# A change to a kernel

A Trainium2 kernel in raw Bass. Each change is traced through the code before it is run; then its result is given, and at the end why.

## The inputs

The reference program's inputs, by name, type and shape:

~~~text
x: float32 [2, 1024, 256]
cond_1024: float32 [2, 256]
L0_cond_weight: float32 [1, 256, 256, 1]
L0_ffn_weight: float32 [256, 256]
L0_ffn_aux_weight1: float32 [256, 256]
L0_ffn_aux_weight2: float32 [256, 256]
L0_ffn_bias: float32 [256]
L1_cond_Wq1: float32 [256, 256]
L1_cond_bq1: float32 [256]
L1_cond_Wq2: float32 [256, 256]
L1_cond_bq2: float32 [256]
L1_cond_Wk1: float32 [256, 256]
L1_cond_bk1: float32 [256]
L1_cond_Wk2: float32 [256, 256]
L1_cond_bk2: float32 [256]
L1_cond_Wv: float32 [512, 256]
L1_cond_bv: float32 [256]
L1_cond_alpha: float32 []
L1_ffn_clip_x: float32 [1]
L1_ffn_clip_down: float32 [1]
L1_ffn_w_gate: float32 [704, 256]
L1_ffn_w_up: float32 [704, 256]
L1_ffn_w_down: float32 [256, 704]
~~~

## The kernel

This version passes the check below. Parts that the changes do not touch are left out, as marked.

~~~python
import math
from contextlib import ExitStack
import concourse.bass as bass
from concourse import mybir
P = 128
B, L, D, I = 2, 1024, 256, 704
DC = D // P
NQ = L // D
TOK = B * L
NT = TOK // P
TPB = L // P
# ... lines 12 to 17 stand in the diff
QMAX = 127.0
MAGIC = 1.5 * 2.0 ** 23
MIX_SCALE = 1.0 / math.sqrt(D)
ATT_SCALE = 1.0 / math.sqrt(D)
# ... lines 22 to 24 left out
I8 = mybir.dt.int8
ALU = mybir.AluOpType
ACT = mybir.ActivationFunctionType
# ... lines 28 to 54 stand in the diff
    ROWS_FIRST = 4
    WARM0 = 30
    AHEAD = 1
    def units_upto(u, on_pool):
        return sum((v in POOL_UNITS) == on_pool for v in range(u + 1))
    def sums(u):
        return 3 if u == 0 else 2 * (u + 1)
    pieces = [(0, 0, "dve", "pool"), (0, 1, "act", "act"), (0, 2, "dve", "pool"), (0, 3, "dve", "pool"),
              (0, 4, "act", "act"), (0, IF, "dve", "dve"),
              (1, 0, "dve", "pool"), (1, 1, "act", "act"), (1, 2, "dve", "pool"), (1, 3, "dve", "pool"),
              (1, 4, "act", "pool"), (1, IF, "dve", "pool"),
              (2, 0, "dve", "pool"), (2, 1, "act", "act"), (2, 2, "dve", "pool"), (2, 3, "dve", "pool"),
# ... lines 67 to 72 stand in the diff
        return sum(q[3] == engine for q in pieces[:pieces.index(piece) + 1])
    with ExitStack() as ctx:
        def sb(name, shape, dt, scope=ctx):
            return scope.enter_context(nc.sbuf_tensor(name, shape, dt))
        def sem(name):
            return ctx.enter_context(nc.semaphore(name))
        ident = sb("ident", [P, P], F32)
        identb = sb("identb", [P, P], BF16)
        ones = sb("ones", [P, P], F32)
        rows = sb("rows", [16, P], F32)
# ... lines 83 to 87 left out
        VW = D + 2
# ... lines 89 to 94 left out
        downT = sb("downT", [P, IC, D], BF16)
        on_s = sb("on_s", [P, 2, D], F32)
        ybc = on_s
        tcol = sb("tcol", [P, NT], F32)
        amax = sb("amax", [P, NT], F32)
# ... lines 100 to 104 left out
        spread = sb("spread", [P, P], F32)
        x1T = sb("x1T", [P, NH, DC, HALF], F32)
        with ExitStack() as scope:
# ... lines 108 to 115 stand in the diff
        outT = sb("outT", [P, DC, TOK], F32)
        with ExitStack() as scope:
            wl = sb("wl", [P, DC, D], F32, scope)
            wmix = sb("wmix", [P, B, DC, D], F32, scope)
# ... lines 120 to 129 left out
        with ExitStack() as scope:
            wgn = sb("wgn", [P, IC, D], F32, scope)
            wun = sb("wun", [P, IC, D], F32, scope)
            wdn = sb("wdn", [P, DC, I], F32, scope)
# ... lines 134 to 136 left out
        sb("hold_weights", [P, 2 * IC * D + DC * I + IC * D // 2], F32)
        with ExitStack() as scope:
            xh = sb("xh", [P, B, DC, NQ * D], F32R, scope)
# ... lines 140 to 154 stand in the diff
            hq = sb("hq", [P, IF, TOK], BF16, scope)
            hqr = sb("hqr", [P, L], BF16, scope)
            xq = sb("xq", [P, DC, TOK], BF16, scope)
            xi = sb("xi", [P, DC, TOK], I8, scope)
            hi8 = sb("hi8", [P, IF, TOK], I8, scope)
            hir = sb("hir", [P, L], I8, scope)
# ... lines 161 to 173 stand in the diff
        for name, n in (("ss", 4), ("s2", 4), ("rt", 4), ("r0", 4), ("t0", 4), ("dn", 4), ("ucol", 2), ("wbcol", 2),
                        ("q1", 4), ("prod", 4), ("bb", 2), ("bb0", 1), ("za", 2), ("zn", 2), ("ea", 2), ("se", 2),
                        ("re", 2), ("nap", 2), ("coef", 2), ("xs", 8), ("xsum", 4), ("vx", 4), ("vc", 4),
                        ("rcol", 4), ("ew", 2), ("sg", 2), ("sg127", 2), ("mx", 2), ("m2", 2), ("nb", 2), ("ls", 4),
# ... lines 178 to 182 left out
        def col(name, i=0, n=1):
            a = cs[name][0] + i
            return small[:, a:a + n]
        def flat(t):
            return t.rearrange("p a b -> p (a b)")
        ld_rows, ld_scal, ld_y, ld_mix = sem("ld_rows"), sem("ld_scal"), sem("ld_y"), sem("ld_mix")
        ld_x = [[sem(f"ld_x{b}{c}") for c in range(DC)] for b in range(B)]
        ld_a1, ld_a2, ld_wf = sem("ld_a1"), sem("ld_a2"), sem("ld_wf")
        ld_qk, ld_v, ld_q1, ld_ffn = sem("ld_qk"), sem("ld_v"), sem("ld_q1"), sem("ld_ffn")
        zeroed, ident_ready, ones_ready = sem("zeroed"), sem("ident_ready"), sem("ones_ready")
# ... lines 193 to 203 left out
        za_ready, ea_ready = sem("za_ready"), sem("ea_ready")
        wv_ready = sem("wv_ready")
        ct_ps, cth_ready, ctl_ready = sem("ct_ps"), sem("cth_ready"), sem("ctl_ready")
        xT_ps, h_ps, tanh_ready = sem("xT_ps"), sem("h_ps"), sem("tanh_ready")
        x1T_ready, x1h_ready, x1l_ready = sem("x1T_ready"), sem("x1h_ready"), sem("x1l_ready")
        q0_ps = sem("q0_ps")
        qh_ready, ql_ready = sem("qh_ready"), sem("ql_ready")
# ... lines 211 to 218 stand in the diff
        pool_step, dve_step = sem("pool_step"), sem("dve_step")
        am_ready, amT_ps = sem("am_ready"), sem("amT_ps")
# ... lines 221 to 237 left out
        def half(n):
            return slice((n % 2) * HALF, (n % 2 + 1) * HALF)
# ... lines 240 to 245 stand in the diff
            return full[:, i, s] if i < IF else short[:, s]
        def x_piece(t, n, c):
            return t[:, c, n * HALF:(n + 1) * HALF]
# ... lines 249 to 284 left out
        def _(act):
# ... lines 286 to 289 left out
            def copy(dst, src, ready):
                act.activation(dst, src, ACT.Copy).then_inc(ready, 1)
# ... lines 292 to 338 left out
            act.wait_ge(za_ready, 3)
            for b in range(B):
                act.activation(col("ea", b), col("za", b), ACT.Exp, bias=col("zn", b)).then_inc(ea_ready, 1)
            act.wait_ge(ld_scal, 48)
            act.activation(col("ew", 0, 2), scal[:, 1:3], ACT.Exp, scale=-1.0).then_inc(sige_ready, 1)
            layer0_out(1)
            mixed_hi(3)
            act.wait_ge(wv_ready, 2)
# ... lines 347 to 388 stand in the diff
                    if kind == "down":
                        act.activation(downT[:, :, c * P:(c + 1) * P],
                                       src[:, 0:IC * P].rearrange("p (i n) -> p i n", i=IC),
                                       ACT.Copy).then_inc(misc_used, 1)
# ... lines 393 to 423 stand in the diff
            copy(x_piece(xq, 0, 1), x_piece(xi, 0, 1), xq_act)
            act.wait_ge(xi_dve, 2)
            copy(x_piece(xq, 1, 0), x_piece(xi, 1, 0), xq_act)
            act.wait_ge(scales_ready, 1)
            def silu(u, s=slice(0, L)):
                act.activation(sil[:, u % 4, s], flat(ps[:, 4 * (u % 2):4 * (u % 2) + 2, :])[:, s], ACT.Silu,
                               scale=gus[:, units[u][0]:units[u][0] + 1]).then_inc(sil_ready, 1)
            def up_copy(u):
# ... lines 432 to 435 left out
                act.activation(upc[:, m % 2, :], flat(ps[:, 4 * (u % 2) + 2:4 * (u % 2) + 4, :]), ACT.Copy,
                               scale=gus[:, up_row:up_row + 1]).then_inc(upc_ready, 1)
# ... lines 438 to 454 left out
            for q in pieces:
                if q[2] == "act":
                    act.activation(piece_of(hi8, hir, q), piece_of(hid, hidr, q), ACT.Copy,
                                   scale=col("ih")).then_inc(rounded["act"], 1)
# ... lines 459 to 465 left out
        def _(dve):
            steps = [0]
            def link(ins):
                steps[0] += 1
                ins.then_inc(dve_step, 1)
                dve.wait_ge(dve_step, steps[0])
# ... lines 472 to 477 stand in the diff
                dve.tensor_tensor(wmix[:, k // DC, k % DC, :], wl[:, k % DC, :], ybc[:, k // DC, :],
                                  ALU.mult).then_inc(v_ready, 1)
            for k in range(1, B * DC, 2):
                dve.wait_ge(v_ready, B * DC)
                w = wmix[:, k // DC, k % DC, :]
                dve.scalar_tensor_tensor(out=outT[:, 0, k * D:(k + 1) * D], in0=w, scalar=1.0, in1=w, op0=ALU.mult,
                                         op1=ALU.mult, accum_out=col("ss", k)).then_inc(ss_ready, 1)
            dve.wait_ge(ss_ready, B * DC)
            dve.tensor_scalar(col("s2", 0, 4), col("ss", 0, 4), MIX_SCALE * MIX_SCALE, 1e-8, ALU.mult,
                              ALU.add).then_inc(s2_ready, 1)
# ... lines 488 to 494 left out
            for k in range(B * DC):
                w = wmix[:, k // DC, k % DC, :]
                dve.tensor_scalar(w, w, col("dn", k), None, ALU.mult).then_inc(w_ready, 1)
# ... lines 498 to 528 left out
            dve.tensor_copy(col("ucol", 0, 4), ps[:, 7, 0:4]).then_inc(vec_ready, 1)
# ... lines 530 to 568 left out
            def rank_one_vectors():
# ... lines 570 to 572 left out
                for b in range(B):
                    into = [col(v, 0, 4).rearrange("p (c b) -> p c b", b=B)[:, :, b] for v in ("vx", "vc")]
                    dve.tensor_scalar(into[0], col("xsum", b * DC, DC), col("nap", b), None,
                                      ALU.mult).then_inc(vxc_ready, 1)
                    dve.tensor_scalar(into[1], cols[:, C_COND + b * DC:C_COND + (b + 1) * DC], col("coef", b), None,
# ... lines 578 to 585 stand in the diff
            for c in range(DC):
                query_lo(0, c, ps[:, c, :])
            layer0_add(3)
# ... lines 589 to 619 stand in the diff
                wn, at_col, n = ((wgn, 0, IC // 2), (wun, IC, IC // 2), (wdn, 2 * IC, DC // 2))[k]
                s = slice(at_col + part * n, at_col + (part + 1) * n)
                link(dve.tensor_reduce(wmax[:, s], wn[:, part * n:(part + 1) * n, :], X_AXIS, ALU.max,
# ... lines 623 to 672 stand in the diff
            dve.reciprocal(col("ix"), col("sx")).then_inc(ix_ready, 1)
            dve.wait_ge(ix_ready, 1)
            def x_round(n, c):
                dve.tensor_scalar(x_piece(xi, n, c), x_piece(outT, n, c), col("ix"), None,
                                  ALU.mult).then_inc(xi_dve, 1)
# ... lines 678 to 682 left out
            dve.tensor_scalar(gus[:], wsc[:, 0:12], col("sx"), None, ALU.mult).then_inc(scales_ready, 1)
# ... lines 684 to 746 left out
        def _(pool):
# ... lines 748 to 756 left out
            def x_lo(b, c, ready):
                pool.wait_ge(xh_ready, DC * b + c + 1)
                pool.tensor_tensor(xl[:, b, c, :], xn[:, b, c, :], xh[:, b, c, :].bitcast(F32),
                                   ALU.subtract).then_inc(ready, 1)
            for m, (at_row, v) in enumerate(vectors):
                if m == ROWS_FIRST:
                    x_lo(0, 0, xl1_ready)
                pool.dma_start(rows[at_row:at_row + v.shape[0], :], v).then_inc(ld_rows, 16)
            for n, s in enumerate((alpha, clip_x, clip_down)):
                pool.dma_start(scal[:, n:n + 1],
                               s.rearrange("(a b) -> a b", a=1).broadcast_to([P, 1])).then_inc(ld_scal, 16)
            steps = [0]
            def link(ins):
                steps[0] += 1
                ins.then_inc(pool_step, 1)
                pool.wait_ge(pool_step, steps[0])
            def x1_lo(n):
                for c in range(DC):
                    pool.wait_ge(x1h_ready, n * DC + c + 1)
                    pool.tensor_tensor(x1l[:, n // 2, c, half(n)], x1T[:, n, c, :],
                                       x1h[:, n // 2, c, half(n)].bitcast(F32), ALU.subtract).then_inc(x1l_ready, 1)
            for c in range(DC):
# ... lines 779 to 789 stand in the diff
                    link(pool.tensor_scalar(w, w, MAGIC + QMAX, MAGIC - QMAX - 1.0, ALU.min, ALU.max))
# ... lines 791 to 796 stand in the diff
                pool.tensor_copy(x_piece(xq, n, c), x_piece(xi, n, c)).then_inc(xq_pool, 1)
            for m, u in enumerate(POOL_UNITS):
                pool.wait_ge(sil_ready, u + 2)
                pool.wait_ge(upc_ready, m + 1)
                pool.tensor_tensor(hidden(u), upc[:, m % 2, :], sil[:, u % 4, :], ALU.mult).then_inc(hid_pool, 1)
# ... lines 802 to 808 left out
        def _(pe):
            def square_T(bank, w):
                for i in range(DC):
                    for o in range(DC):
                        last = pe.transpose(ps[:, bank, i * D + o * P:i * D + (o + 1) * P], w[:, o, i * P:(i + 1) * P],
# ... lines 814 to 824 left out
            def three_passes(dst, operands, before=None):
                passes = [p for ah, al, bh, bl in operands for p in ((ah, bh), (ah, bl), (al, bh))]
                for n, (a, b) in enumerate(passes):
                    if before:
                        before(n)
                    last = pe.matmul(dst, a, b, start=(n == 0), stop=(n == len(passes) - 1))
                return last
# ... lines 832 to 921 left out
            def query(g, c, bank):
                b = g // 2
                pe.wait_ge(x1l_ready, DC * (g + 1))
# ... lines 925 to 927 left out
            pe.wait_ge(ctl_ready, DC * NH)
            pe.wait_ge(gl_ready, 1)
            for c in range(DC):
                query(0, c, c).then_inc(q0_ps, 1)
            x_T(3)
            project(3)
            def value(v, bank):
                b, t = v // TPB, slice((v % TPB) * P, (v % TPB + 1) * P)
                if v % 4 == 0:
# ... lines 937 to 1001 stand in the diff
                dst = ps[:, own_bank.get((kind, c), MISC), :].bitcast(BF16)
                for i in range(IC):
                    if k < 2:
                        m = P if i < IF else IREST
                        last = pe.transpose(dst[:, i * P:i * P + m], w8[k][0:m, i * D + c * P:i * D + (c + 1) * P],
                                            identb[0:m, 0:m])
                    elif i < IF:
                        last = pe.transpose(dst[:, i * P:(i + 1) * P], w8[k][:, c * I + i * P:c * I + (i + 1) * P],
                                            identb[:])
                    else:
                        pe.transpose(dst[:, i * P:(i + 1) * P], w8[k][:, (c + 1) * I - P:(c + 1) * I], identb[:])
                        last = pe.transpose(dst[0:IREST, i * P:(i + 1) * P], w8[k][:, (c + 1) * I - IREST:(c + 1) * I],
# ... lines 1014 to 1041 stand in the diff
                    for k in range(DC):
                        for n, (w, v) in enumerate(((wvf[:, DC + k, :], "vx"), (wvf[:, k, :], "vc"))):
# ... lines 1044 to 1071 stand in the diff
                for side in range(1 if i < IF else 2):
                    lo, m = (0, P) if i < IF else (side * IREST, IREST)
                    t = t0 + side * L + a * HALF
                    h = t // HALF
# ... lines 1076 to 1081 left out
                    for c in range(DC):
                        last = pe.matmul(ps[lo:lo + m, 4 * k + 2 * g + a, :], (gateT, upT)[g][:, c, i * P:i * P + m],
                                         xq[:, c, t:t + HALF], start=(c == 0), stop=(c == DC - 1))
                return last.then_inc(up_ps if g else gate_ps, 1)
            def up_read(u):
# ... lines 1087 to 1093 stand in the diff
                for u in range(2):
                    for g in range(2):
                        if u == 1 and g == 0 and a == 0:
                            pe.wait_ge(misc_used, misc_reads(misc_order[-1]))
                        ffn_half(u, g, a)
            def gate(u):
# ... lines 1100 to 1159 left out
def kernel(**inputs):
# ... lines 1161 to 1165 left out
    for name in INPUTS:
# ... lines 1167 to 1170 left out
        args.append(nc.dram_tensor(f"in_{name}", a.shape, mybir.dt.from_np(a.dtype), kind="ExternalInput").ap())
    args.append(nc.dram_tensor("result", (B, L, D), F32, kind="ExternalOutput").ap())
# ... lines 1173 to 1175 left out
~~~

## The check

Each version is built for the chip and then run in the instruction-level simulator with its race detector on. The run must end, and the outputs must be finite and agree with the reference within bounds. A version can fail by a data race, a semaphore race, a deadlock, NaN or inf, wrong values, a read of memory that it has not written, or a refusal by the build. The simulator fills memory that was never written with NaN and refuses most reads of bytes that still belong to an earlier tile.

## Change 1, to the kernel above

~~~diff
--- before.py
+++ after.py
@@ -12,6 +12,9 @@
 HALF = 512
 NH = TOK // HALF
 NG = NH
+QP = 256
+NP = TOK // QP
+PPB = L // QP
 IF = I // P
 IREST = I - IF * P
 IC = IF + 1
@@ -28,27 +31,23 @@
 X_AXIS = mybir.AxisListType.X
 assert 2 * IREST == P and DC == 2 and B == 2
 def misc_schedule():
-    extra = {}
+    after_scores = {}
     for g in range(1, NG):
         for c in range(DC):
-            extra[4 * (g - 1) + 1 + c] = [("query", g, c)]
-    extra[1].insert(0, ("rank", 0))
-    for j, v in ((3, 12), (4, 13), (7, 14), (8, 15)):
-        extra[j] = [("value", v)]
-    extra[11], extra[12], extra[13] = [("gate", 0)], [("gate", 1)], [("up", 0)]
-    order = []
-    for j in range(NT):
-        if j >= 3:
-            order.append(("out", j - 3))
-        order += extra.get(j, [])
-    order += [("out", NT - 3), ("out", NT - 2), ("out", NT - 1), ("down", 0), ("down", 1), ("up", 1)]
-    return extra, order
+            after_scores[2 * (g - 1) + c] = ("query", g, c)
+    after_attend = {4: ("gate", 0), 5: ("gate", 1), 6: ("up", 0)}
+    order = [("rank", 0), after_scores[0], after_scores[1]]
+    for g in range(2, NP):
+        order.append(("out", g - 2))
+        order += [t[g] for t in (after_scores, after_attend) if g in t]
+    at_end = [("up", 1), ("out", NP - 2), ("down", 0), ("down", 1), ("tile", 0), ("tile", 1)]
+    return after_scores, after_attend, at_end, order + at_end
 def build_block(nc, x, cond, mix_w, l0_w, l0_a1, l0_a2, l0_bias, wq1, bq1, wq2, bq2, wk1, bk1, wk2, bk2,
                 wv, bv, alpha, clip_x, clip_down, w_gate, w_up, w_down, out):
-    extra, misc_order = misc_schedule()
+    after_scores, after_attend, at_end, misc_order = misc_schedule()
     misc_at = {item: n for n, item in enumerate(misc_order)}
     def misc_reads(item):
-        return sum(i[0] not in ("query", "value", "rank") for i in misc_order[:misc_at[item] + 1])
+        return sum(i[0] not in ("query", "rank") for i in misc_order[:misc_at[item] + 1])
     units = [(i, tp * L) for tp in range(B) for i in range(IF)] + [(IF, 0)]
     NU = len(units)
     POOL_UNITS = [1, 3, 5, 7, 9]
@@ -67,6 +66,10 @@
               (2, 4, "act", "pool"),
               (3, 0, "dve", "pool"), (3, 1, "act", "act"), (3, 2, "dve", "pool"), (3, 3, "dve", "pool"),
               (3, 4, "act", "act")]
+    def low_half_on(g, k):
+        return "dve" if k == 3 or (g == NP - 1 and k > 0) else "pool"
+    def low_halves(g, k, engine):
+        return sum(low_half_on(i, j) == engine for i in range(g + 1) for j in range(4) if (i, j) <= (g, k))
     def rounded_upto(piece, engine):
         return sum(q[2] == engine for q in pieces[:pieces.index(piece) + 1])
     def widened_upto(piece, engine):
@@ -108,8 +111,8 @@
             xn = sb("xn", [P, B, DC, NQ * D], F32, scope)
         with ExitStack() as scope:
             yst = sb("yst", [P, NH, DC, HALF], F32, scope)
-        prob = sb("prob", [P, 2, L], F32)
-        pth = sb("pth", [P, 2, TPB, P], F32R)
+        prob = sb("prob", [P, TPB, QP], F32)
+        pth0 = sb("pth0", [P, TPB, QP], F32R)
         with ExitStack() as scope:
             cth = sb("cth", [P, 2, DC, HALF], F32R, scope)
             ctl = sb("ctl", [P, 2, DC, HALF], F32R, scope)
@@ -140,15 +143,19 @@
             xl = sb("xl", [P, B, DC, NQ * D], F32R, scope)
             x1h = sb("x1h", [P, B, DC, L], F32R, scope)
             x1l = sb("x1l", [P, B, DC, L], F32R, scope)
-            vh = sb("vh", [P, NT, D], F32R, scope)
-            vl = sb("vl", [P, NT, D], F32R, scope)
+            vh = sb("vh", [P, NT, VW], F32R, scope)
+            vl = sb("vl", [P, NT, VW], F32R, scope)
             with ExitStack() as inner:
                 wTh = sb("wTh", [P, B, DC, D], F32R, inner)
                 wTl = sb("wTl", [P, B, DC, D], F32R, inner)
                 mh = sb("mh", [P, DC, D], F32R, inner)
                 ml = sb("ml", [P, DC, D], F32R, inner)
             with ExitStack() as inner:
-                ptl = sb("ptl", [P, 2, TPB, P], F32R, inner)
+                ptl = sb("ptl", [P, 2, TPB, QP], F32R, inner)
+        pth = [pth0, xh[:, 1].rearrange("p c n -> p (c n)").rearrange("p (k q) -> p k q", k=TPB)]
+        maxima = downT.rearrange("p i d -> p (i d)").bitcast(F32)
+        kmax = maxima[:, 0:2 * QP].rearrange("p (h q) -> p h q", h=2)
+        qmax = maxima[:, 2 * QP:3 * QP]
         with ExitStack() as scope:
             hid = sb("hid", [P, IF, TOK], F32, scope)
             hidr = sb("hidr", [P, L], F32, scope)
@@ -161,13 +168,10 @@
             sil = sb("sil", [P, 4, L], F32, scope)
             upc = sb("upc", [P, 2, L], F32, scope)
         ps = ctx.enter_context(nc.psum_tensor("ps", [P, 8, HALF], F32))
-        MISC = 7
-        own_bank = {("out", NT - 1): 6, ("down", 0): 4, ("down", 1): 5, ("up", 1): 7}
-        def attended(j):
-            return ps[:, 6, (j % 2) * D:(j % 2 + 1) * D] if j < NT - 1 else ps[:, 3, 0:D]
-        def probT_bank(j, a):
-            return a + (4 if j < NT - 1 else 0)
-        EARLY_V = 12
+        MISC, MAXB = 7, 6
+        own_bank = {("up", 1): 1, ("down", 0): 2, ("down", 1): 3, ("tile", 0): MAXB, ("tile", 1): 0}
+        def value_bank(v):
+            return (6, 7, 4, 5)[v] if v < 4 else (5, 7, 4)[v % 3]
         AMAX_BANK, HMAX_BANK = 1, 5
         cs = {}
         at = 0
@@ -211,8 +215,9 @@
         v_ps, vh_ready, vl_ready = sem("v_ps"), sem("vh_ready"), sem("vl_ready")
         vxc_ready, rcol_ready = sem("vxc_ready"), sem("rcol_ready")
         misc_ps, misc_used = sem("misc_ps"), sem("misc_used")
-        s_ps, nb_ready, p_ready = sem("s_ps"), sem("nb_ready"), sem("p_ready")
-        t_ps, pth_ready, ptl_ready = sem("t_ps"), sem("pth_ready"), sem("ptl_ready")
+        s_ps, kmax_ready, kmaxT_ps = sem("s_ps"), sem("kmax_ready"), sem("kmaxT_ps")
+        top_ready, top_ps, d_ready, p_ready = sem("top_ready"), sem("top_ps"), sem("d_ready"), sem("p_ready")
+        pth_ready, ptl_ready = sem("pth_ready"), {e: sem(f"ptl_ready_{e}") for e in ("dve", "pool")}
         o_ps, o_ready = sem("o_ps"), sem("o_ready")
         sige_ready = sem("sige_ready")
         winv_ready, w8_ready = sem("winv_ready"), sem("w8_ready")
@@ -240,6 +245,10 @@
         def hidden(u):
             i, t = units[u]
             return hid[:, i, t:t + L] if i < IF else hidr[:]
+        def queries(t, g, k):
+            return t[:, 0, k, (g // 2) % 2 * HALF + g % 2 * QP:(g // 2) % 2 * HALF + (g % 2 + 1) * QP]
+        def query_group(t, g, c):
+            return t[:, 0, c, half(g)]
         def piece_of(full, short, piece):
             n, i = piece[:2]
             s = slice(n * HALF, (n + 1) * HALF)
@@ -347,42 +356,40 @@
             for c in range(DC):
                 copy(wvh[:, c, 0:D], wvf[:, DC + c, :], wv_ready)
             def query_hi(g, c, src):
-                act.activation(xh[:, g // 2, c, half(g)], src, ACT.Identity, bias=col("ucol", c)).then_inc(qh_ready, 1)
+                act.activation(query_group(xh, g, c), src, ACT.Identity, bias=col("ucol", c)).then_inc(qh_ready, 1)
             layer0_out(2)
             for c in range(DC):
                 act.wait_ge(q0_ps, c + 1)
                 query_hi(0, c, ps[:, c, :])
             layer0_out(3)
             def value_hi(v, bank):
-                copy(vh[:, v, :], ps[:, bank, 0:D], vh_ready)
-            def softmax(j):
-                act.wait_ge(nb_ready, j + 1)
-                if j >= 2:
-                    act.wait_ge(t_ps, 2 * (j - 1))
-                if j >= 4:
-                    act.wait_ge(o_ready, j - 3)
-                act.activation(prob[:, j % 2, :], ps[:, 2 * (j % 2):2 * (j % 2) + 2, :], ACT.Exp,
-                               bias=col("nb", j % 2), scale=ATT_SCALE,
-                               accum_out=col("ls", j % 4)).then_inc(p_ready, 1)
-            def probT_hi(j):
-                for a in range(2):
-                    act.wait_ge(t_ps, 2 * j + a + 1)
-                    if j >= 2:
-                        act.wait_ge(o_ps, j - 1)
-                    copy(pth[:, j % 2, a * 4:(a + 1) * 4, :], ps[:, probT_bank(j, a), :], pth_ready)
-            def out_hi(j):
-                act.wait_ge(misc_ps, misc_at[("out", j)] + 1)
+                copy(vh[:, v, 0:D], ps[:, bank, 0:D], vh_ready)
+            def softmax(g):
+                for k in range(4):
+                    act.wait_ge(d_ready, 4 * g + k + 1)
+                    act.activation(prob[:, 2 * k:2 * k + 2, :], prob[:, 2 * k:2 * k + 2, :], ACT.Exp,
+                                   scale=ATT_SCALE).then_inc(p_ready, 1)
+                    if k == 0 and g >= 2:
+                        act.wait_ge(o_ps, 2 * (g - 1))
+                    act.wait_ge(p_ready, 4 * g + k + 1)
+                    copy(pth[g % 2][:, 2 * k:2 * k + 2, :], prob[:, 2 * k:2 * k + 2, :], pth_ready)
+            def out_hi(item):
+                act.wait_ge(misc_ps, misc_at[item] + 1)
                 act.wait_ge(rcol_ready, DC)
+                kind, n = item
+                g, tiles = (n, 2) if kind == "out" else (NP - 1, 1)
+                at_token = g * QP + (0 if kind == "out" else n * P)
+                src = ps[:, own_bank.get(item, MISC), 0:tiles * D].rearrange("p (t c q) -> p t c q", t=tiles, c=DC)
                 for c in range(DC):
-                    ins = act.activation(outT[:, c, j * P:(j + 1) * P], ps[:, own_bank.get(("out", j), MISC), c * P:(c + 1) * P], ACT.Identity,
-                                         bias=col("rcol", c * B + j // TPB))
+                    ins = act.activation(outT[:, c, at_token:at_token + tiles * P].rearrange("p (t q) -> p t q", t=tiles),
+                                         src[:, :, c, :], ACT.Identity, bias=col("rcol", c * B + g // PPB))
                 ins.then_inc(misc_used, 1)
             def extra_read(item):
                 act.wait_ge(misc_ps, misc_at[item] + 1)
                 if item[0] == "query":
                     query_hi(item[1], item[2], ps[:, MISC, :])
-                elif item[0] == "value":
-                    value_hi(item[1], MISC)
+                elif item[0] in ("out", "tile"):
+                    out_hi(item)
                 else:
                     src = ps[:, own_bank.get(item, MISC), :].bitcast(BF16)
                     kind, c = item
@@ -393,31 +400,23 @@
                     else:
                         act.activation((gateT if kind == "gate" else upT)[:, c, :], src[:, 0:I],
                                        ACT.Copy).then_inc(misc_used, 1)
-            for v in range(EARLY_V):
-                if v == 4:
-                    softmax(0)
+            for v in range(NT):
                 act.wait_ge(v_ps, v + 1)
-                value_hi(v, 4 + (v + 2) % 4)
+                value_hi(v, value_bank(v))
+            extra_read(after_scores[0])
+            softmax(0)
+            extra_read(after_scores[1])
             softmax(1)
-            for j in range(1, NT):
-                if j >= 2:
-                    probT_hi(j - 2)
-                if j >= 3:
-                    out_hi(j - 3)
-                if j >= 2:
-                    softmax(j)
-                for item in extra.get(j, []):
-                    if item[0] != "rank":
-                        extra_read(item)
-            probT_hi(NT - 2)
-            probT_hi(NT - 1)
-            out_hi(NT - 3)
+            for g in range(2, NP):
+                extra_read(("out", g - 2))
+                if g in after_scores:
+                    extra_read(after_scores[g])
+                softmax(g)
+                if g in after_attend:
+                    extra_read(after_attend[g])
             act.activation(col("junk"), ones[:, 0:1], ACT.Silu)
-            for item in misc_order[misc_at[("out", NT - 2)]:]:
-                if item[0] == "out":
-                    out_hi(item[1])
-                else:
-                    extra_read(item)
+            for item in at_end:
+                extra_read(item)
             act.wait_ge(ix_ready, 1)
             act.activation(x_piece(xi, 0, 1), x_piece(outT, 0, 1), ACT.Copy, scale=col("ix")).then_inc(xi_act, 1)
             act.wait_ge(xi_act, 1)
@@ -472,6 +471,10 @@
             def low(dst, src, hi, ready):
                 dve.tensor_tensor(dst, src, hi.bitcast(F32), ALU.subtract).then_inc(ready, 1)
             dve.memset(ones[:], 1.0).then_inc(ones_ready, 1)
+            dve.wait_ge(ones_ready, 1)
+            pairs = ones[:, 0:2 * NT].rearrange("p (v n) -> p v n", n=2)
+            dve.tensor_copy(vh[:, :, D:VW], pairs).then_inc(ones_ready, 1)
+            dve.tensor_scalar(vl[:, :, D:VW], pairs, 0.0, None, ALU.mult).then_inc(ones_ready, 1)
             dve.wait_ge(ld_y, 16)
             dve.wait_ge(ld_mix, 16)
             for k in range(B * DC):
@@ -578,8 +581,8 @@
                                       ALU.mult).then_inc(vxc_ready, 1)
             def query_lo(g, c, src):
                 dve.wait_ge(qh_ready, g * DC + c + 1)
-                dve.scalar_tensor_tensor(out=xl[:, g // 2, c, half(g)], in0=src, scalar=col("ucol", c),
-                                         in1=xh[:, g // 2, c, half(g)].bitcast(F32), op0=ALU.add,
+                dve.scalar_tensor_tensor(out=query_group(xl, g, c), in0=src, scalar=col("ucol", c),
+                                         in1=query_group(xh, g, c).bitcast(F32), op0=ALU.add,
                                          op1=ALU.subtract).then_inc(ql_ready, 1)
             layer0_add(2)
             broadcast_softmax()
@@ -589,31 +592,50 @@
             def value_lo(v, bank):
                 dve.wait_ge(vh_ready, v + 1)
                 dve.tensor_scalar(tcol[:, v:v + 1], ps[:, bank, D:D + 1], col("bb0"), None, ALU.add)
-                low(vl[:, v, :], ps[:, bank, 0:D], vh[:, v, :], vl_ready)
-            def row_max(j):
-                dve.wait_ge(s_ps, j + 1)
-                if j >= 2:
-                    dve.wait_ge(p_ready, j - 1)
-                link(dve.tensor_reduce(col("mx", j % 2), flat(ps[:, 2 * (j % 2):2 * (j % 2) + 2, :]), X_AXIS, ALU.max))
-                link(dve.tensor_tensor(col("m2", j % 2), col("mx", j % 2), tcol[:, j:j + 1], ALU.add))
-                dve.tensor_scalar(col("nb", j % 2), col("m2", j % 2), tcol[:, j:j + 1], -ATT_SCALE, ALU.subtract,
-                                  ALU.mult).then_inc(nb_ready, 1)
-            def probT_lo(j):
-                for a in range(2):
-                    dve.wait_ge(pth_ready, 2 * j + a + 1)
-                    low(flat(ptl[:, j % 2, a * 4:(a + 1) * 4, :]), ps[:, probT_bank(j, a), :],
-                        flat(pth[:, j % 2, a * 4:(a + 1) * 4, :]), ptl_ready)
-            def attention_out(j):
-                dve.wait_ge(p_ready, j + 1)
-                link(dve.reciprocal(col("rl", j % 2), col("ls", j % 4)))
-                dve.wait_ge(o_ps, j + 1)
-                if j >= 2:
-                    dve.wait_ge(misc_ps, misc_at[("out", j - 2)] + 1)
-                dve.tensor_scalar(on_s[:, j % 2, :], attended(j), col("rl", j % 2), None,
-                                  ALU.mult).then_inc(o_ready, 1)
-            def out_max(j):
-                dve.wait_ge(misc_used, misc_reads(("out", j)))
-                dve.tensor_reduce(amax[:, j:j + 1], outT[:, :, j * P:(j + 1) * P], mybir.AxisListType.XY, ALU.max,
+                low(vl[:, v, 0:D], ps[:, bank, 0:D], vh[:, v, 0:D], vl_ready)
+            def key_max(g, h):
+                dve.wait_ge(s_ps, 2 * g + h + 1)
+                ins = dve.tensor_reduce(kmax[:, h, :], flat(ps[:, 2 * h:2 * h + 2, :]).rearrange("p (k q) -> p q k", k=4),
+                                        X_AXIS, ALU.max)
+                if h:
+                    link(ins)
+                    dve.tensor_tensor(kmax[:, 0, :], kmax[:, 0, :], kmax[:, 1, :], ALU.max).then_inc(kmax_ready, 1)
+            def query_max(g):
+                t = tcol[:, 2 * g:2 * g + 2]
+                dve.wait_ge(kmaxT_ps, g + 1)
+                link(dve.tensor_reduce(col("mx", 0, 2), ps[:, MAXB, 0:QP].rearrange("p (t k) -> p t k", t=2), X_AXIS,
+                                       ALU.max))
+                link(dve.tensor_tensor(col("m2", 0, 2), col("mx", 0, 2), t, ALU.add))
+                dve.tensor_tensor(col("nb", 0, 2), col("m2", 0, 2), t, ALU.subtract).then_inc(top_ready, 1)
+            def distances(g):
+                dve.wait_ge(top_ps, g + 1)
+                link(dve.tensor_copy(qmax, ps[:, MAXB, QP:2 * QP]))
+                for k in range(4):
+                    if g >= 1:
+                        e = low_half_on(g - 1, k)
+                        dve.wait_ge(ptl_ready[e], low_halves(g - 1, k, e))
+                    dve.tensor_tensor(prob[:, 2 * k:2 * k + 2, :], ps[:, k, :].rearrange("p (k q) -> p k q", k=2),
+                                      qmax.unsqueeze(1).broadcast_to([P, 2, QP]), ALU.subtract).then_inc(d_ready, 1)
+            def prob_lo(g):
+                for k in range(4):
+                    if low_half_on(g, k) == "dve":
+                        dve.wait_ge(pth_ready, 4 * g + k + 1)
+                        low(ptl[:, g % 2, 2 * k:2 * k + 2, :], prob[:, 2 * k:2 * k + 2, :],
+                            pth[g % 2][:, 2 * k:2 * k + 2, :], ptl_ready["dve"])
+            def attention_out(g, tiles=(0, 1)):
+                dve.wait_ge(o_ps, 2 * g + tiles[-1] + 1)
+                for t in tiles:
+                    link(dve.reciprocal(col("rl", t), ps[:, 4 + t, D:D + 1]))
+                if g >= 1:
+                    dve.wait_ge(misc_ps, misc_at[("out", g - 1)] + 1)
+                for t in tiles:
+                    dve.tensor_scalar(on_s[:, t, :], ps[:, 4 + t, 0:D], col("rl", t), None,
+                                      ALU.mult).then_inc(o_ready, 1)
+            def out_max(item):
+                kind, n = item
+                at_token, width, to = (n * QP, QP, n) if kind == "out" else ((NP - 1) * QP + n * P, P, NP - 1 + n)
+                dve.wait_ge(misc_used, misc_reads(item))
+                dve.tensor_reduce(amax[:, to:to + 1], outT[:, :, at_token:at_token + width], mybir.AxisListType.XY, ALU.max,
                                   apply_absolute_value=True).then_inc(am_ready, 1)
             def ffn_weight_scales(k, part):
                 dve.wait_ge(ld_ffn, 16 * 7)
@@ -623,50 +645,57 @@
                                        apply_absolute_value=True))
                 link(dve.tensor_scalar(wsc[:, s], wmax[:, s], 1.0 / QMAX, None, ALU.mult))
                 dve.reciprocal(winv[:, s], wsc[:, s]).then_inc(winv_ready, 1)
-            for v in range(EARLY_V):
-                value_lo(v, 4 + (v + 2) % 4)
-                if v == 3:
-                    dve.wait_ge(vl_ready, 2)
-                    row_max(0)
+            def extra_lo(item):
+                dve.wait_ge(misc_ps, misc_at[item] + 1)
+                query_lo(item[1], item[2], ps[:, MISC, :])
+            for v in range(NT):
+                if v == 4:
+                    key_max(0, 0)
+                    key_max(0, 1)
+                value_lo(v, value_bank(v))
                 if v == 7:
                     rank_one_vectors()
+                if v == 9:
+                    dve.wait_ge(vl_ready, 2)
+                    query_max(0)
             dve.wait_ge(misc_ps, misc_at[("rank", 0)] + 1)
             for c in range(DC):
                 dve.scalar_tensor_tensor(out=col("rcol", c * B, B), in0=col("coef", 0, 2),
                                          scalar=cols[:, C_BV + c:C_BV + c + 1],
                                          in1=ps[:, MISC, 2 * c:2 * c + 2],
                                          op0=ALU.mult, op1=ALU.add).then_inc(rcol_ready, 1)
-            row_max(1)
-            for j in range(1, NT):
-                items = [i for i in extra.get(j, []) if i[0] in ("query", "value")]
-                def extra_lo(item):
-                    dve.wait_ge(misc_ps, misc_at[item] + 1)
-                    if item[0] == "query":
-                        query_lo(item[1], item[2], ps[:, MISC, :])
-                    else:
-                        value_lo(item[1], MISC)
-                if j in (2, EARLY_V):
-                    dve.wait_ge(vl_ready, EARLY_V if j == 2 else NT)
-                if j >= 2:
-                    probT_lo(j - 2)
-                    row_max(j)
-                if j >= 3:
-                    out_max(j - 3)
-                if j >= 2:
-                    attention_out(j - 2)
-                for item in items:
-                    extra_lo(item)
-                if 3 <= j < 9:
-                    ffn_weight_scales((j - 3) // 2, (j - 3) % 2)
-            probT_lo(NT - 2)
-            probT_lo(NT - 1)
-            out_max(NT - 3)
-            attention_out(NT - 2)
-            attention_out(NT - 1)
-            out_max(NT - 2)
-            out_max(NT - 1)
-            dve.wait_ge(am_ready, NT)
-            dve.tensor_reduce(col("am"), amax[:], X_AXIS, ALU.max).then_inc(am_ready, 1)
+            distances(0)
+            extra_lo(after_scores[0])
+            key_max(1, 0)
+            prob_lo(0)
+            dve.wait_ge(vl_ready, NT)
+            for g in range(1, NP):
+                if g >= 2:
+                    key_max(g, 0)
+                key_max(g, 1)
+                if g in after_scores:
+                    extra_lo(after_scores[g])
+                query_max(g)
+                distances(g)
+                if g < NP - 1:
+                    attention_out(g - 1)
+                    prob_lo(g)
+                    if g >= 2:
+                        out_max(("out", g - 2))
+                    if g <= 3:
+                        ffn_weight_scales(g - 1, 0)
+                        ffn_weight_scales(g - 1, 1)
+                else:
+                    prob_lo(g)
+                    attention_out(g - 1)
+                    out_max(("out", g - 2))
+            attention_out(NP - 1, (0,))
+            out_max(("out", NP - 2))
+            attention_out(NP - 1, (1,))
+            for t in range(2):
+                out_max(("tile", t))
+            dve.wait_ge(am_ready, NP + 1)
+            dve.tensor_reduce(col("am"), amax[:, 0:NP + 1], X_AXIS, ALU.max).then_inc(am_ready, 1)
             dve.wait_ge(amT_ps, 1)
             link(dve.tensor_scalar(spread[:], ps[:, AMAX_BANK, 0:P], col("sg127", 0), None, ALU.mult, ALU.max,
                                    accum_out=col("sx")))
@@ -779,11 +808,12 @@
                 x_lo(1, c, xl1_ready)
             for n in range(NH):
                 x1_lo(n)
-            for k, wn in enumerate((wgn, wun, wdn)):
+            def ffn_weight(k, rows):
+                wn = (wgn, wun, wdn)[k]
                 pool.wait_ge(winv_ready, 2 * (k + 1))
                 if k == 1:
                     pool.wait_ge(w8_ready, IC)
-                for i in range(IC if k < 2 else DC):
+                for i in rows:
                     j = k * IC + i
                     w = wn[:, i, :]
                     link(pool.tensor_scalar(w, w, winv[:, j:j + 1], MAGIC, ALU.mult, ALU.add))
@@ -791,6 +821,19 @@
                     width = D if k < 2 else I
                     pool.tensor_scalar(w8[k][:, i * width:(i + 1) * width], w, -MAGIC, 1.0, ALU.add,
                                        ALU.mult).then_inc(w8_ready, 1)
+            def prob_lo(g):
+                for k in range(4):
+                    if low_half_on(g, k) == "pool":
+                        pool.wait_ge(pth_ready, 4 * g + k + 1)
+                        pool.tensor_tensor(ptl[:, g % 2, 2 * k:2 * k + 2, :], prob[:, 2 * k:2 * k + 2, :],
+                                           pth[g % 2][:, 2 * k:2 * k + 2, :].bitcast(F32),
+                                           ALU.subtract).then_inc(ptl_ready["pool"], 1)
+            for g in range(NP):
+                prob_lo(g)
+                if 1 <= g < NP - 1:
+                    k, part = (g - 1) // 2, (g - 1) % 2
+                    n = (IC if k < 2 else DC) // 2
+                    ffn_weight(k, range(part * n, (part + 1) * n))
             pool.wait_ge(ix_ready, 1)
             for m, (n, c) in enumerate([(1, 1)] + [(n, c) for n in range(2, NH) for c in range(DC)]):
                 pool.wait_ge(xi_dve, m + 3)
@@ -937,65 +980,73 @@
                     pe.wait_ge(x1l_ready, DC * (v // 4 + 1))
                 return three_passes(ps[:, bank, 0:VW], [(x1h[:, b, k, t], x1l[:, b, k, t], wvh[:, k, :], wvl[:, k, :])
                                                         for k in range(DC)])
-            def scores(j):
-                b, t = j // TPB, slice((j % TPB) * P, (j % TPB + 1) * P)
-                pe.wait_ge(ql_ready, DC * (j // 4 + 1))
-                if j == 0:
-                    pe.wait_ge(x1l_ready, DC * 2)
-                if j < 2:
+            def scores(g, midway=None):
+                b = g // PPB
+                pe.wait_ge(ql_ready, DC * (g // 2 + 1))
+                pe.wait_ge(x1l_ready, DC * 2 * (b + 1))
+                if g == 0:
                     pe.wait_ge(tanh_ready, DC * NH)
-                else:
-                    pe.wait_ge(p_ready, j - 1)
-                for a in range(2):
-                    s = slice(a * HALF, (a + 1) * HALF)
-                    last = three_passes(ps[:, 2 * (j % 2) + a, :],
-                                        [(xh[:, b, k, t], xl[:, b, k, t], x1h[:, b, k, s], x1l[:, b, k, s])
-                                         for k in range(DC)])
-                last.then_inc(s_ps, 1)
-            def prob_T(j):
-                pe.wait_ge(p_ready, j + 1)
-                for a in range(2):
-                    if j == 0:
-                        pe.wait_ge(vl_ready, EARLY_V)
-                    elif j < NT - 1:
-                        pe.wait_ge(ptl_ready, 2 * j + a - 1)
-                    for k in range(4):
-                        last = pe.transpose(ps[:, probT_bank(j, a), k * P:(k + 1) * P],
-                                            prob[:, j % 2, (4 * a + k) * P:(4 * a + k + 1) * P], ident[:])
-                    last.then_inc(t_ps, 1)
-            def attend(j):
-                b = j // TPB
-                if j >= 2:
-                    pe.wait_ge(o_ready, j - 1)
-                if j % TPB == 0:
-                    pe.wait_ge(vl_ready, max(TPB * (b + 1), EARLY_V))
-                pe.wait_ge(ptl_ready, 2 * j + 1)
-                def before(n):
-                    if n == 12:
-                        pe.wait_ge(ptl_ready, 2 * j + 2)
-                three_passes(attended(j),
-                             [(pth[:, j % 2, k, :], ptl[:, j % 2, k, :], vh[:, b * TPB + k, :], vl[:, b * TPB + k, :])
-                              for k in range(TPB)], before).then_inc(o_ps, 1)
+                for k in range(TPB):
+                    if g >= 1 and k % 2 == 0:
+                        pe.wait_ge(d_ready, 4 * (g - 1) + k // 2 + 1)
+                    if midway and k == 4:
+                        midway()
+                    t = slice(k * P, (k + 1) * P)
+                    last = three_passes(ps[:, k // 2, k % 2 * QP:(k % 2 + 1) * QP],
+                                        [(x1h[:, b, c, t], x1l[:, b, c, t], queries(xh, g, c), queries(xl, g, c))
+                                         for c in range(DC)])
+                    if k % 4 == 3:
+                        last.then_inc(s_ps, 1)
+            def key_max_T(g):
+                pe.wait_ge(kmax_ready, g + 1)
+                for t in range(2):
+                    last = pe.transpose(ps[:, MAXB, t * P:(t + 1) * P], kmax[:, 0, t * P:(t + 1) * P], ident[:])
+                last.then_inc(kmaxT_ps, 1)
+            def spread_top(g):
+                pe.wait_ge(top_ready, g + 1)
+                for t in range(2):
+                    last = pe.transpose(ps[:, MAXB, QP + t * P:QP + (t + 1) * P], col("nb", t).broadcast_to([P, P]),
+                                        ident[:])
+                last.then_inc(top_ps, 1)
+            def attend(g, also=None):
+                b = g // PPB
+                if g == 0:
+                    pe.wait_ge(vl_ready, NT)
+                    pe.wait_ge(ones_ready, 3)
+                for t in range(2):
+                    if g >= 1:
+                        pe.wait_ge(o_ready, 2 * (g - 1) + t + 1)
+                    def before(n):
+                        if t == 0 and n % 6 == 0:
+                            e = low_half_on(g, n // 6)
+                            pe.wait_ge(ptl_ready[e], low_halves(g, n // 6, e))
+                        if also and (t, n) in also:
+                            also[(t, n)]()
+                    q = slice(t * P, (t + 1) * P)
+                    three_passes(ps[:, 4 + t, 0:VW],
+                                 [(pth[g % 2][:, k, q], ptl[:, g % 2, k, q], vh[:, b * TPB + k, :], vl[:, b * TPB + k, :])
+                                  for k in range(TPB)], before).then_inc(o_ps, 1)
             def misc_turn(item):
                 if misc_at[item] == 0:
-                    pe.wait_ge(vl_ready, EARLY_V - 2)
+                    pe.wait_ge(vl_ready, NT)
                     return
                 kind, *at_ = [i for i in misc_order[:misc_at[item]] if i not in own_bank][-1]
                 if kind == "query":
                     pe.wait_ge(ql_ready, DC * at_[0] + at_[1] + 1)
-                elif kind == "value":
-                    pe.wait_ge(vl_ready, at_[0] + 1)
                 elif kind == "rank":
                     pe.wait_ge(rcol_ready, DC)
                 else:
                     pe.wait_ge(misc_used, misc_reads((kind, *at_)))
-            def out_T(j):
-                if ("out", j) not in own_bank:
-                    misc_turn(("out", j))
-                pe.wait_ge(o_ready, j + 1)
-                for c in range(DC):
-                    last = pe.transpose(ps[:, own_bank.get(("out", j), MISC), c * P:(c + 1) * P], on_s[:, j % 2, c * P:(c + 1) * P], ident[:])
-                last.then_inc(misc_ps, 1)
+            def out_T(item):
+                kind, n = item
+                g, tiles = (n, (0, 1)) if kind == "out" else (NP - 1, (n,))
+                pe.wait_ge(o_ready, 2 * g + tiles[-1] + 1)
+                for m, t in enumerate(tiles):
+                    for c in range(DC):
+                        at_col = m * D + c * P
+                        last = pe.transpose(ps[:, own_bank.get(item, MISC), at_col:at_col + P],
+                                            on_s[:, t, c * P:(c + 1) * P], ident[:])
+                return last
             def ffn_weight_T(kind, c):
                 k = {"gate": 0, "up": 1, "down": 2}[kind]
                 pe.wait_ge(w8_ready, {"gate": IC, "up": 2 * IC, "down": 2 * IC + DC}[kind])
@@ -1014,28 +1065,29 @@
                                             identb[:])
                 return last
             def do_extra(item):
-                if own_bank.get(item, MISC) == MISC:
+                if item not in own_bank:
                     misc_turn(item)
+                elif item[0] in ("up", "down"):
+                    pe.wait_ge(d_ready, 4 * (NP - 1) + own_bank[item] + 1)
                 if item[0] == "query":
                     last = query(item[1], item[2], MISC)
-                elif item[0] == "value":
-                    last = value(item[1], MISC)
+                elif item[0] in ("out", "tile"):
+                    last = out_T(item)
                 elif item[0] == "rank":
                     last = rank_columns()
                 else:
                     last = ffn_weight_T(*item)
                 last.then_inc(misc_ps, 1)
-            for v in range(EARLY_V):
-                if v == 0:
-                    pe.wait_ge(wv_ready, 8)
-                    pe.wait_ge(za_ready, 3)
-                if v == 2:
-                    pe.wait_ge(x1T_ready, DC * NH)
-                if v in (4, 8):
-                    scores(v // 4 - 1)
-                if v >= 4:
-                    pe.wait_ge(vl_ready, v - 3)
-                value(v, 4 + (v + 2) % 4).then_inc(v_ps, 1)
+            def values(vs):
+                for v in vs:
+                    if v == 0:
+                        pe.wait_ge(wv_ready, 8)
+                        pe.wait_ge(za_ready, 3)
+                    if v == 2:
+                        pe.wait_ge(x1T_ready, DC * NH)
+                    if v >= 4:
+                        pe.wait_ge(vl_ready, v - 2)
+                    value(v, value_bank(v)).then_inc(v_ps, 1)
             def rank_columns():
                 pe.wait_ge(vxc_ready, 2 * B)
                 for m in range(DC):
@@ -1044,28 +1096,26 @@
                             last = pe.matmul(ps[:, MISC, 2 * m:2 * m + 2], w[:, m * P:(m + 1) * P], col(v, k * B, B),
                                              start=(k == 0 and n == 0), stop=(k == DC - 1 and n == 1))
                 return last
-            for j in range(1, NT):
-                if j >= 2:
-                    scores(j)
-                if j >= 3:
-                    out_T(j - 3)
-                items = extra.get(j, [])
-                if j >= 2:
-                    attend(j - 2)
-                for item in items[:1]:
-                    do_extra(item)
-                prob_T(j - 1)
-                for item in items[1:]:
-                    do_extra(item)
-            prob_T(NT - 1)
-            out_T(NT - 3)
-            attend(NT - 2)
-            attend(NT - 1)
-            for item in misc_order[misc_at[("out", NT - 2)]:]:
-                if item[0] == "out":
-                    out_T(item[1])
-                else:
-                    do_extra(item)
+            values(range(4))
+            scores(0)
+            values(range(4, 9))
+            key_max_T(0)
+            values(range(9, 13))
+            spread_top(0)
+            values(range(13, NT))
+            do_extra(("rank", 0))
+            do_extra(after_scores[0])
+            for g in range(1, NP):
+                scores(g, (lambda: do_extra(("out", g - 2))) if g >= 2 else None)
+                if g in after_scores:
+                    do_extra(after_scores[g])
+                attend(g - 1, {(0, 15): lambda: key_max_T(g), (1, 3): lambda: spread_top(g)})
+                if g in after_attend:
+                    do_extra(after_attend[g])
+            for item in at_end[:-2]:
+                do_extra(item)
+            attend(NP - 1, {(1, 12): lambda: do_extra(("tile", 0))})
+            do_extra(("tile", 1))
             def ffn_half(u, g, a):
                 i, t0 = units[u]
                 k = u % 2
@@ -1087,7 +1137,7 @@
                 return (upc_ready, units_upto(u, True)) if u in POOL_UNITS else multiplied(u)
             def spread_max(column, bank):
                 return pe.transpose(ps[:, bank, 0:P], column.broadcast_to([P, P]), ident[:])
-            pe.wait_ge(am_ready, NT + 1)
+            pe.wait_ge(am_ready, NP + 2)
             spread_max(col("am"), AMAX_BANK).then_inc(amT_ps, 1)
             keep_warm(0, 14)
             for a in range(2):
~~~

### Trace

1. Hunks in order.
 - Constants: QP=256, NP=8, PPB=4.
 - `misc_schedule` gives a new order for misc bank 7. `low_half_on`/`low_halves` split the low halves of the probabilities between dve and pool.
 - Buffers: `prob` and `pth0` become [P,8,256], `ptl` doubles, and `vh`/`vl` widen to 258. `pth[1]` aliases `xh[:, 1]`; `kmax`/`qmax` alias `downT`.
 - PSUM: MAXB=6, new `own_bank`, new `value_bank`. New semaphores: kmax, kmaxT, top, d, and `ptl_ready` per engine.
 - Act: query slots, softmax in place, `out_hi` over two tiles, new order.
 - Dve: ones/zeros columns, key and query maxima, distances, new loop.
 - Pool: low halves interleaved with weight rounding.
 - PE: scores transposed, `key_max_T`, `spread_top`, new `attend`, new tail. The `am_ready` count becomes NP+2.

2. Space. The xh scope holds 4 × 16384 + 2 × 16512 + `ptl` 16384 = 114944 bytes. The later scope holds hid 40960, hidr 4096, hq 20480, hqr 2048, xq 8192, xi 4096, hi8 10240, hir 1024, sil 16384, upc 8192 = 115712. The later scope still sets the peak, so nothing grows. `prob` and `pth0` keep their 8192 bytes each.

3. Does `ptl` overwrite live data? The old 8 KiB covered only wTh and wTl; 16 KiB also covers mh and ml. Their readers are in omitted lines. Printed `query` waits on `gl_ready`, which suggests other operands, but the operand lines of `query` are not shown. Earlier PE readers are ordered: `ptl` is first written after `pth_ready`, which follows `d_ready` and `s_ps`, and PE issues scores after those stages. No printed line shows a later reader.

4. `pth[1]` in `xh[:, 1]`: 2 × 1024 = 2048 = 8 × 256 elements, F32R. Queries now live in `t[:, 0, c, half(g)]`. Group 2 overwrites group 0's half. Its PE turn is `after_scores[2]`, after scores(2), while scores(0) and scores(1) were the readers of half 0; matmuls complete in program order, and act waits on `misc_ps`. Group 3 comes at indices 4 and 5, after scores(2) and scores(3). `scores(2)` needs `ql_ready` 4, from after_scores 0 and 1; scores(4) needs 6; scores(6) needs 8. All are supplied earlier.

5. Value banks. v=0..3 use 6,7,4,5; v=4 uses 7, v=5 uses 4, v=6 uses 5, v=7 uses 7. The wait `vl_ready, v - 2` gives 2 at v=4 (bank 7 held v=1), 4 at v=6 (bank 5 held v=3), and 13 at v=15 (bank 5 held v=12). Bank 6 is free by `key_max_T(0)`, since v=8 already waited for 6.

6. Scores and maxima. k//2 puts keys in banks 0..3, two 256-column groups per bank, the first finished before the second starts. `s_ps` rises at k=3 and 7, matching 2g+h+1. Can `key_max(g,0)` overwrite `kmax` while PE transposes it? `query_max(g-1)` waited for `kmaxT_ps` on the same queue first. Within a pair, `link(ins)` on h=1 waits before both halves are combined. Bank 6 alternates: transposes to columns 0..255, dve reads, `top_ready`, spread to 256..511, `top_ps`, dve copy. Every handoff has its wait, so bank 6 does not collide.

7. Distances and `prob`. For g≥1 dve waits for the low half of (g-1,k), which itself waited for `pth_ready`, so the act copy and the low-half read are both finished. PE rewrites bank k only after `d_ready` 4(g-1)+k+1. Act waits `d_ready` before the in-place exp and its own `p_ready` before copying. For reuse of `pth[g % 2]`, act waits `o_ps` 2(g-1), exactly the two increments per group through attend(g-2); `ptl` follows through `pth_ready`.

8. Sum column. `vh[:, :, D:VW]` receives 1 and `vl` receives 0, from `ones` after `ones_ready` 1; PE waits 3 before attend(0). Value copies write 0:D only, so the columns survive. Column D sums high and low probabilities, and dve takes its reciprocal under `link` after `o_ps`. All `ones_ready` increments printed come from dve in order.

9. Misc order. The PE sequence is rank, q(1,0), q(1,1), out0, q(2,0), out1, q(2,1), out2, q(3,0), gate0, out3, q(3,1), gate1, out4, up0, out5, up1, out6, down0, down1, tile0, tile1. `misc_schedule` builds the same list and act reads in it. For out6, `misc_turn` skips up1 and waits `misc_reads(("out",5))` = 9, which counts out0..5, gate0, gate1, up0.

10. Does the `downT` alias break? down0's own bank wait is `d_ready` 31, which does not count k=3 of distances(7), also a reader of `qmax`. Act's write to `downT` for i=4 does overlap `qmax`. However act ran softmax(7) first, with `act.wait_ge(d_ready, 4 * g + k + 1)` up to 32. The write is ordered after the last read.

11. Tail banks. up1 in bank 1 waits `d_ready` 30, down in banks 2 and 3 waits 31 and 32. tile0 in bank 6 and tile1 in bank 0 wait `o_ready` 15 and 16, which follow distances(7) on dve. Outputs give amax columns 0..6, tiles give 7 and 8: nine increments, then one more, so `NP + 2` is exact. Every tail-bank read precedes `misc_used`, then `am_ready`, then the FFN.

12. Deadlock at the start: query_max(0) follows value_lo(9); `key_max_T(0)` precedes values 9..12, and v=12 needs only `vl_ready` 10. In trip g=3 PE's scores(3) needs distances(2); attend(2) needs `o_ready` from attention_out(1), issued in dve trip 2; key_max_T(3) and spread_top(3) inside attend(2) are satisfied by dve before distances(3), and attention_out(2) then gets `o_ps` 6. In the last trip attention_out(6) needs out5, placed midway through scores(7). For tile0, attention_out(7,(0,)) waits out6 and `o_ps` 15, both before the t=1 pass reaches n=12. The out_max in between needs only act's out6. No cycle appears.

13. Pool: trips 1..6 give k 0,0,1,1,2,2 with 3,3,3,3,1,1 rows. winv 2, 4, 6 arrive in dve trips 1, 2, 3, after dve finishes what it needs from that trip's predecessors. The low half of trip g precedes the weight wait, so distances(g+1) is not held by a later winv.

14. Operands. Dve distances read one PSUM tensor plus SBUF `qmax`; pool touches SBUF only, and the Trainium skill says GpSimd cannot access PSUM. Matmul outputs of 256 or 258 fp32 fit one 2 KiB bank, as the skill's PSUM page requires. The interleaved transposes go to bank 6, so attention groups in banks 4 and 5 keep their written bits.

15. Forecast: no fault was found. The riskiest new access is the `downT` write over `qmax`, closed by act's wait on `d_ready` 32. Some doubt remains over the omitted readers of mh and ml. A pass is expected.

Verdict before the run: it passes the check (chance of passing: 80 in 100).

### Result

The version passed the check. It also gave the right result on a Trainium2 chip.

## Why change 1 passed

A near version failed with a data race:

~~~text
PsumBankConflict: PSUM bank conflict (core 0): DVE READ(ps) and the earlier PE WRITE(ps) both use PSUM bank 4, partitions 0-31, and nothing orders them: the earlier instruction is PE instruction #275 and engine DVE is only synchronized with PE instructions through #268.
Prior Instruction I-1698 :  PE Matmult wait:S[x1l_ready]>=2 out=[dt.float32@ps_set+2048:[[4096, 128], [1, 258]]] in=[dt.float32r@wvh_set:[[516, 128], [1, 258]], dt.float32r@x1h_set:[[4096, 128], [1, 128]]] start_tensor_calc=True stop_tensor_calc=False tile_size=(128, 128) tile_position=(0, 0) 
[cut]
~~~

From that version to this one:

~~~diff
--- before.py
+++ after.py
@@ -172,5 +172,5 @@
         own_bank = {("up", 1): 1, ("down", 0): 2, ("down", 1): 3, ("tile", 0): MAXB, ("tile", 1): 0}
         def value_bank(v):
-            return (4, 5, 7)[v % 3]
+            return (6, 7, 4, 5)[v] if v < 4 else (5, 7, 4)[v % 3]
         AMAX_BANK, HMAX_BANK = 1, 5
         cs = {}
@@ -1084,7 +1084,7 @@
                         pe.wait_ge(wv_ready, 8)
                         pe.wait_ge(za_ready, 3)
-                    if v == 1:
+                    if v == 2:
                         pe.wait_ge(x1T_ready, DC * NH)
-                    if v >= 3:
+                    if v >= 4:
                         pe.wait_ge(vl_ready, v - 2)
                     value(v, value_bank(v)).then_inc(v_ps, 1)
~~~

The easiest place to break was the first use of PSUM banks 4 and 5 by the values, straight after the layer-0 work. `value_bank` gives `(6, 7, 4, 5)[v] if v < 4`, so v=0 and v=1 go to banks 6 and 7. Bank 4 is first written at v=2, where `if v == 2:` makes PE wait on `x1T_ready` for DC*NH = 8. The removed loop had the same pairing: `4 + (v + 2) % 4` also starts 6, 7, 4, 5, with the same wait at v=2.

The near version used `(4, 5, 7)[v % 3]`, so v=0 wrote bank 4, while its `x1T_ready` wait stood at v=1. The message's PE write fits v=0: `ps_set+2048` is bank 4 (2048 / 512), with 258 columns, operands `wvh` and `x1h`, and `x1l_ready` ≥ 2 = DC·(0//4+1). That count covers only the first half-block of tokens, so it does not order the later layer-0 reads.

The DVE reader is not named. It is likely `layer0_add(3)`, which DVE issues after `query_lo(0, ...)`; its lines are left out.

The rule comes from the message: two engines on one bank and the same partitions need an order. The Trainium skill's PSUM page says the same per bank and quadrant.

The trace in hindsight. The forecast was right. One detail of step 3 is false: the wait printed inside `query` is on `x1l_ready`, and `pe.wait_ge(gl_ready, 1)` stands outside it, before the loop that calls `query(0, c, c)`. The verdict did not depend on it. The recounted space totals, the other waits and the order hold.

Step 5 came nearest to the deciding place but tested only the reuse of banks that the values had already written, such as 13 at v=15. It did not ask who still read banks 4 and 5 before v=2, and did not quote `pe.wait_ge(x1T_ready, DC * NH)`. Step 15 named the `downT` write over `qmax` as riskiest; step 10 closes that soundly, but the near version failed elsewhere.

Step 3 rested on left-out readers of `mh` and `ml`. The simulator's clean run settles that doubt for the simulator; the correct chip result is separate evidence for that run.

To carry over. When a change remaps which PSUM banks a stage uses, check each bank's first new write against the previous stage's last reader, and check that the wait covering that reader stands before that write, as well as the reuse within the stage.
